# A change to a kernel

A Trainium2 kernel in raw Bass. Each change is traced through the code before it is run; then its result is given, and at the end why.

## The inputs

From the reference program:

~~~python
kernel_name = 'mk_flamingo_gated_d2_seqx_r8_3fe86b'
~~~

The reference program's inputs, by name, type and shape:

~~~text
x: float32 [16, 128, 256]
ctx_2048: float32 [16, 128, 256]
itok_BxS_0_1023: int32 [16, 128]
g_xattn: float32 [2]
g_ffn: float32 [2]
L0_xattn_ssm_kernel: float32 [16, 256]
L0_xattn_D: float32 [16]
L0_ffn_Wr: float32 [16, 256]
L0_ffn_bias: float32 [16]
L0_ffn_Wg: float32 [16, 256, 128]
L0_ffn_Wu: float32 [16, 256, 128]
L0_ffn_Wd: float32 [16, 128, 256]
L0_ffn_sWg: float32 [256, 128]
L0_ffn_sWu: float32 [256, 128]
L0_ffn_sWd: float32 [128, 256]
L1_xattn_W_kvc: float32 [256, 64]
L1_xattn_W_dq: float32 [256, 96]
L1_xattn_W_uq: float32 [96, 2048]
L1_xattn_W_qr: float32 [96, 1024]
L1_xattn_W_uk: float32 [64, 2048]
L1_xattn_W_kr: float32 [64, 64]
L1_xattn_W_uv: float32 [64, 2048]
L1_xattn_W_o: float32 [2048, 256]
L1_ffn_w1: float32 [682, 256]
L1_ffn_w3: float32 [682, 256]
L1_ffn_w2: float32 [256, 682]
~~~

## The kernel

This version passes the check below. Parts that the changes do not touch are left out, as marked.

~~~python
import concourse.bass as bass
from concourse import mybir
from contextlib import ExitStack
B, S, D = 16, 128, 256
NT = 16
DK = D // 128
E, I = 16, 128
NH0, HD0 = 16, 8
NB = 47
H, HD, KVC, QC, R = 16, 128, 64, 96, 64
HID = 682
NC = (HID + 127) // 128
LAST = HID - (NC - 1) * 128
NPAIR = HD0 * (HD0 + 1) // 2
PA = 21
PB = NPAIR - PA
LN_EPS = 1e-5
W_EPS = 1e-9
NEG = -1e30
LOOKBACK = 8
FFN_ROWS = (26, 27)
FFN_SCALE = 24
DVE_SUM = 256
EARLY = 10
UP_BANKS = ((0, 1), (3, 4))
DOWN_BANKS = ((2, 5), (0, 1), (3, 4), (6, 7))
PARTNER = [(i + 16) % 32 for i in range(32)]
SCALE = 1.0 / (HD + R) ** 0.5
C_ID, C_COS, C_SIN, C_K4 = 0, 128, 256, 384
C_TRI, C_THR, C_IOTA, C_BLK, C_UP = 512, 768, 784, 800, 800 + NB
C_J = C_UP + 128
C_B = C_J + HD0
C_TOK = C_B + B
NCF = C_TOK + NT
def flamingo_kernel(nc, x, ctxd, segT, gates, ssm, ssmD, WrT, rbias, Wg, Wu, Wd, sWg, sWu, sWd,
                    Wkvc, Wdq, WuqT, Wqr, WukT, Wkr, WuvT, Wo, w1T, w3T, w2T, constf, out):
    f32, bf16, i32, u32 = mybir.dt.float32, mybir.dt.bfloat16, mybir.dt.int32, mybir.dt.uint32
    ALU = mybir.AluOpType
    ACT = mybir.ActivationFunctionType
    AX = mybir.AxisListType.X
    def diag(d):
        return (d * HD0 - d * (d - 1) // 2) * B
    ctx = ExitStack()
    with ctx:
        def sb(name, shape, dt=f32):
            return ctx.enter_context(nc.sbuf_tensor(name, shape, dt))
        def sem(name):
            return ctx.enter_context(nc.semaphore(name))
# ... lines 49 to 54 left out
        X = sb("X", [128, NT, D])
        XN = sb("XN", [128, NT, D])
        CT = sb("CT", [128, DK, NT, 128])
        QT = sb("QT", [128, DK, NT, 128])
        WE = sb("WE", [128, (DK * E * 2 * I) + E * D])
        WGU = WE[:, 0:DK * E * 2 * I].rearrange("p (k e c) -> p k e c", k=DK, e=E)
        WD = WE[:, DK * E * 2 * I:].rearrange("p (e d) -> p e d", e=E)
# ... lines 62 to 67 left out
        WN = sb("WN", [QC, H // 2, 2, KVC])
        WRA = WE[0:QC, 9216:10240].rearrange("p (m a c) -> p m a c", m=H // 2, a=2)
        R2 = sb("R2", [128, 1536])
        CW = sb("CW", [128, H // 2, D])
        Wk2 = sb("Wk2", [128, DK, 2, KVC])
        Wkrs = sb("Wkrs", [KVC, R])
        Wdqs = sb("Wdqs", [128, DK, QC])
        st = sb("st", [128, NT, 6])
        mv = sb("mv", [128, NT, 2])
        rstd = sb("rstd", [128, NT])
        shift = sb("shift", [128, NT])
        mhalf = sb("mhalf", [128, NT])
        mone = sb("mone", [128, NT])
        second = sb("second", [128, NT])
        expsum = sb("expsum", [128, NT])
# ... lines 83 to 94 left out
        AR = sb("AR", [128, 15872])
        def ar(lo, n):
            return AR[:, lo:lo + n]
        T = ar(0, 4096).rearrange("p (h l) -> p h l", h=NH0)
# ... lines 99 to 105 left out
        RT = ar(6144, 2048)
        SG = 8192
# ... lines 108 to 129 left out
        Q = WE[:, 0:2048].rearrange("p (u h n) -> p u h n", u=2, h=2)
        P = WE[:, 2048:4096].rearrange("p (u i k) -> p u i k", u=2, i=8)
        PT = WE[:, 4096:6144].rearrange("p (u i k) -> p u i k", u=2, i=8)
        ra = WE[:, 6144:7168].rearrange("p (u n) -> p u n", u=2)
        rbm = WE[:, 7168:8192].rearrange("p (u n) -> p u n", u=2)
        CTf = CT[:, :, :, :].rearrange("p k t n -> p (k t n)")
        QTf = QT[:, :, :, :].rearrange("p k t n -> p (k t n)")
        OT = [v.rearrange("p (m b q) -> p m b q", m=H // 2, b=4) for v in (CTf, QTf)]
        xb = XNf[:, 0:1024].rearrange("p (b d) -> p b d", b=4)
        xbT = XNf[:, 1024:2048].rearrange("p (k n) -> p k n", k=DK)
        qc = [XNf[0:QC, 2048 + 512 * i:2560 + 512 * i] for i in range(2)]
# ... lines 141 to 157 left out
        rs = R2[:, 0:16].rearrange("p (u i) -> p u i", u=2)
        nm = R2[:, 16:32].rearrange("p (u i) -> p u i", u=2)
        ri = R2[:, 48:64].rearrange("p (u i) -> p u i", u=2)
        PSt = ctx.enter_context(nc.psum_tensor("PS", [128, 8, 512], f32))
        def bank(k, n=1):
            return PSt[:, k, :] if n == 1 else PSt[:, k:k + n, :]
        Xn = nc.dram_tensor("Xn", [NT * 128, D], f32, kind="Internal").ap()
        YG = nc.dram_tensor("YG", [NB * 128, D], f32, kind="Internal").ap()
        Z = nc.dram_tensor("Z", [NH0, 384], f32, kind="Internal").ap()
        Xm = nc.dram_tensor("Xm", [B, S, D], f32, kind="Internal").ap()
# ... lines 168 to 194 left out
        s.expsum = sem("expsum")
# ... lines 196 to 229 left out
        s.xn3_T = sem("xn3_T")
        s.qc_ready = sem("qc_ready")
        s.qc_sb = sem("qc_sb")
        s.proj_n = sem("proj_n")
        s.s_ready = sem("s_ready")
# ... lines 235 to 275 left out
        s.slots = sem("slots")
# ... lines 277 to 281 left out
        s.rope_read = sem("rope_read")
        s.proj = sem("proj")
        s.q_r = sem("q_r")
        s.p_norm = sem("p_norm")
        s.kr_w = sem("kr_w")
        s.kr_mul = sem("kr_mul")
        s.kr_ready = sem("kr_ready")
        s.xn4 = sem("xn4")
        s.split_lo = sem("split_lo")
        s.g_lo = sem("g_lo")
        s.mask = sem("mask")
        s.kr_sb = sem("kr_sb")
        s.scale_sb = sem("scale_sb")
        s.ternary = sem("ternary")
        s.scale_r = sem("scale_r")
        s.w_last = sem("w_last")
# ... lines 298 to 304 left out
        s.ln3_stats = sem("ln3_stats")
        s.rstd3 = sem("rstd3")
        s.d_stats = sem("d_stats")
        s.rstd4 = sem("rstd4")
        s.rope_mul = sem("rope_mul")
# ... lines 310 to 312 left out
        gat = [sem(f"gat{i}") for i in range(4)]
        ctx_in = [s.ctx0, s.ctx1, s.ctx2, s.ctx3]
        x_in = [s.x0, s.x1, s.x2, s.x3]
        yg_out = [s.yg0, s.yg1, s.yg2, s.yg3]
        block = ctx.enter_context(nc.Block())
        @block.sync
        def _(sp):
            def rows_in(c):
                sp.dma_start(X[:, 4 * c:4 * c + 4, :], x[:, 4 * c:4 * c + 4, :]).then_inc(x_in[c], 16)
            def context_in(c):
                sp.dma_start(CT[:, :, 4 * c:4 * c + 4, :], ctxd[:, :, 4 * c:4 * c + 4, :]).then_inc(ctx_in[c], 16)
            def toeplitz_in(c):
                src = bass.AP(Z.tensor, 384 * 4 * c, [[1, 128], [384, 4], [1, 256]])
                sp.dma_start(T[:, 4 * c:4 * c + 4, :], src).then_inc(toep[c], 16)
            sp.dma_start(dsb[:, :], ssmD.unsqueeze(1)).then_inc(s.ssm, 16)
            sp.wait_ge(s.zk_set, 1)
            sp.dma_start(zk[:, 127:383], ssm).then_inc(s.ssm, 16)
# ... lines 330 to 392 left out
        def _(act):
            act.dma_start(CT[:, :, 0:4, :], ctxd[:, :, 0:4, :]).then_inc(ctx_in[0], 16)
            act.dma_start(gt[:, :], gates.unsqueeze(0).to_broadcast([128, 4])).then_inc(s.small, 16)
            def normalise(t, signal):
                nc.scalar.activation(XN[:, t, :], X[:, t, :], ACT.Identity, bias=shift[:, t:t + 1],
                                     scale=rstd[:, t:t + 1]).then_inc(signal, 1)
            def squares(h):
                act.wait_ge(ctx_in[h // 4], 16)
                if h >= 2:
                    act.wait_ge(s.y_ready, h - 1)
                nc.scalar.activation(kv[:, h % 2, :, 0:HD0 * B], CT[:, :, h, :], ACT.Square).then_inc(s.kv_sq, 1)
# ... lines 404 to 419 left out
            def shared_parts(g):
                act.wait_ge(s.sh_up, g + 1)
                nc.scalar.activation(shs[:, g, :], bank(UP_BANKS[g % 2][0]), ACT.Silu)
                if g >= 2:
                    act.wait_ge(s.sh_h, g - 1)
                nc.scalar.activation(shu[:, g % 2, :], bank(UP_BANKS[g % 2][1]), ACT.Copy).then_inc(s.sh_copied, 1)
# ... lines 426 to 445 left out
            L = RT[:, 0:256]
            nc.scalar.activation(second[:, :], second[:, :], ACT.Exp)
            nc.scalar.activation(L, L, ACT.Exp).then_inc(s.exp_r, 1)
            for g in range(1, 4):
                shared_parts(g)
            for n in range(NB + 4):
                if n < NB:
# ... lines 453 to 455 left out
                    nc.scalar.activation(xgT[:, n % 2, :, :], bank(n % 2)[:, 0:256].rearrange("p (k t) -> p k t", k=DK),
                                         ACT.Copy).then_inc(s.xg_T, 1)
                m = n - 1
                if 0 <= m < NB:
# ... lines 460 to 467 left out
            def latent(g, c):
                if c < 2:
                    act.wait_ge(s.xn3_xp, 2 * g + c + 1)
                    nc.scalar.activation(xbT[:, :, c * 256:(c + 1) * 256], bank(4 if g else 4 + c).rearrange("p (k n) -> p k n", k=DK),
                                         ACT.Copy).then_inc(s.xn3_T, 1)
                else:
                    act.wait_ge(s.qc_ready, g + 1)
                    nc.scalar.activation(qc[g % 2], bank(4 if g else 6)[0:QC, :], ACT.Copy).then_inc(s.qc_sb, 1)
            def q_nope(u):
                act.wait_ge(s.proj_n, u + 1)
                if u >= 2:
                    act.wait_ge(s.s_ready, 2 * u - 2)
                nc.scalar.activation(Q[0:64, u % 2, 0, :], bank(2)[0:64, :], ACT.Copy)
                nc.scalar.activation(Q[64:128, u % 2, 1, :], bank(2)[64:128, :], ACT.Copy).then_inc(s.q_n, 1)
            act.wait_ge(s.ab_w, 8 * 16)
            nc.scalar.activation(Wkrs[:, :], Wkrs[:, :], ACT.Copy, scale=SCALE).then_inc(s.kr_w, 1)
            for c in range(4):
                act.wait_ge(s.kc_ready, c + 1)
                nc.scalar.activation(K01[0:64, :, 32 * c:32 * c + 32].rearrange("p b s -> p s b"),
                                     bank(c % 2)[0:64, :].rearrange("p (s b) -> p s b", b=B), ACT.Copy).then_inc(s.kc_sb, 1)
            for c in range(2):
                act.wait_ge(s.ab_ready, c + 1)
                nc.scalar.activation(WN[:, 4 * c:4 * c + 4, :, :], bank(4 + c)[0:QC, :].rearrange("p (m a c) -> p m a c", a=2, c=KVC),
                                     ACT.Copy, scale=SCALE).then_inc(s.ab_sb, 1)
            for c in range(4):
                act.wait_ge(s.cw_ready, c + 1)
                nc.scalar.activation(CW[:, 2 * c:2 * c + 2, :], bank(6 + c % 2).rearrange("p (m d) -> p m d", m=2),
                                     ACT.Copy).then_inc(s.cw_sb, 1)
            for c in range(2):
                act.wait_ge(s.kt_ready, c + 1)
                nc.scalar.activation(KVr[:, 8 * c:8 * c + 8, :], bank(6 + c).rearrange("p (b c) -> p b c", b=8), ACT.Copy).then_inc(s.kt_sb, 1)
            def split_rows(g, t):
                act.wait_ge(s.xn4_xp, 2 * g + t + 1)
                if g >= 2:
                    act.wait_ge(s.up_ready, NC * (g - 1))
                nc.scalar.activation(xp[g % 2][0][:, :, t * 256:(t + 1) * 256],
                                     bank(t if g else 4).rearrange("p (k n) -> p k n", k=DK), ACT.Copy).then_inc(s.split_hi, 1)
            for c in range(3):
                latent(0, c)
# ... lines 507 to 558 left out
        def _(pe):
# ... lines 560 to 562 left out
            def transpose_rows(u):
                pe.wait_ge(s.xn1, 2 * u + 2)
                if u >= 2:
                    pe.wait_ge(s.x_T, u - 1)
                for t in range(2):
                    for k in range(DK):
                        ins = tr(bank(6 + u % 2)[:, (2 * t + k) * 128:(2 * t + k + 1) * 128],
                                 XN[:, 2 * u + t, k * 128:(k + 1) * 128], ident)
                ins.then_inc(s.x_xp, 1)
# ... lines 572 to 606 left out
            def shared_up(g, c):
                if g >= 2:
                    pe.wait_ge(s.sh_copied, g - 1)
                for k in range(DK):
                    ins = mm(bank(UP_BANKS[g % 2][c]), sWgu[:, k, c, :], QT[:, k, 4 * g:4 * g + 4, :].rearrange("p t n -> p (t n)"),
                             start=(k == 0), stop=(k == DK - 1))
                if c:
                    ins.then_inc(s.sh_up, 1)
            def logits(lo, hi):
                for t in range(lo, hi):
                    for k in range(DK):
                        ins = mm(bank(2)[:, t * E:(t + 1) * E], QT[:, k, t, :], Wr[:, k, :], start=(k == 0), stop=(k == DK - 1))
                return ins
# ... lines 620 to 631 left out
            def shared_down(g):
                pe.wait_ge(s.sh_h, g + 1)
                for t in range(4):
                    ins = mm(bank(DOWN_BANKS[g][t // 2])[:, (t % 2) * 256:(t % 2 + 1) * 256], shs[:, g, t * 128:(t + 1) * 128], sWdn[:, :],
                             start=True, stop=True)
                ins.then_inc(s.sh_dn, 1)
            def turn_rows(t, b3, lo):
                for k in range(DK):
                    ins = tr(bank(b3)[:, lo + k * 128:lo + (k + 1) * 128], XN[:, t, k * 128:(k + 1) * 128], ident)
                return ins
# ... lines 642 to 687 left out
            def spread():
                pe.wait_ge(s.spread, 1)
                pe.wait_ge(s.h_ready, NB)
                for v in range(4):
                    ins = mm(bank(3)[:, v * B:(v + 1) * B], SP4[:, v, :], cf[:, C_B:C_B + B], start=True, stop=True)
                ins.then_inc(s.spread_ps, 1)
# ... lines 694 to 696 left out
            for n in range(NB + 3):
# ... lines 698 to 727 left out
                if 0 <= m < NB:
# ... lines 729 to 733 left out
                    mm(bank(6 + m % 2)[:, 0:D], hT[:, m % 2, :], WD[:, bass.ds(experts.pop(m), 1), :].rearrange("p e d -> p (e d)"),
                       start=True, stop=True).then_inc(s.y_blk, 1)
            spread()
            LATENT = (2, 4, 5)
            def latent(g, c):
                if g >= 2:
                    pe.wait_ge(s.res3, 8 * (g - 1) + LATENT[c] - 9)
                elif g == 1 and c == 0:
                    pe.wait_ge(s.qc_sb, 1)
                if c < 2:
                    pe.wait_ge(s.xn3, 4 * g + 2 * c + 2)
                    if c and g:
                        pe.wait_ge(s.xn3_T, 2 * g + c)
                    elif g:
                        pe.wait_ge(s.qc_ready, g)
                    for b in range(2):
                        for k in range(DK):
                            ins = tr(bank(4 if g else 4 + c)[:, k * 256 + b * 128:k * 256 + (b + 1) * 128], xb[:, 2 * c + b, k * 128:(k + 1) * 128], ident)
                    ins.then_inc(s.xn3_xp, 1)
                elif g == 0:
                    for n in range(2):
                        pe.wait_ge(s.xn3_T, n + 1)
                        for k in range(DK):
                            ins = mm(bank(6)[0:QC, n * 256:(n + 1) * 256], Wdqs[:, k, :], xbT[:, k, n * 256:(n + 1) * 256],
                                     start=(k == 0), stop=(k == DK - 1))
                    ins.then_inc(s.qc_ready, 1)
                else:
                    pe.wait_ge(s.xn3_T, 2 * g + 2)
                    for k in range(DK):
                        ins = mm(bank(4)[0:QC, :], Wdqs[:, k, :], xbT[:, k, :], start=(k == 0), stop=(k == DK - 1))
                    ins.then_inc(s.qc_ready, 1)
            def project(u):
                g, m = u // 8, u % 8
                if m == 0:
                    pe.wait_ge(s.qc_sb, g + 1)
                if u:
                    pe.wait_ge(s.q_n, u)
                    mm(bank(2), WN[:, m, :, :].rearrange("p a c -> p (a c)"), qc[g % 2], start=True, stop=True).then_inc(s.proj_n, 1)
                    pe.wait_ge(s.rope_read, u)
                mm(bank(3), WRA[:, m, :, :].rearrange("p a c -> p (a c)"), qc[g % 2], start=True, stop=True).then_inc(s.proj, 1)
                if u == 0:
                    mm(bank(2), WN[:, m, :, :].rearrange("p a c -> p (a c)"), qc[g % 2], start=True, stop=True).then_inc(s.proj_n, 1)
            def scores(u):
                g = u // 8
                pe.wait_ge(s.q_n, u + 1)
                for a, keys in enumerate((K01, K10)):
                    pe.wait_ge(s.q_r, 2 * u + a + 1)
                    if u >= 1:
                        pe.wait_ge(s.exp_done, 2 * u - 1 + a)
                    mm(bank(a), identb, maskb[:, 4 * g:4 * g + 4, :].rearrange("p b k -> p (b k)"), start=True, stop=False)
                    for b in range(4):
                        ins = mm(bank(a)[:, b * 128:(b + 1) * 128], Q[:, u % 2, a, b * 128:(b + 1) * 128], keys[:, 4 * g + b, :],
                                 start=False, stop=(b == 3))
                    ins.then_inc(s.s_ready, 1)
            def transpose_probs(u):
                pe.wait_ge(s.p_norm, u + 1)
                if u >= 1:
                    pe.wait_ge(s.pt_sb, u)
                for i in range(8):
                    ins = tr(bank(5 + i // 4)[:, (i % 4) * 128:(i % 4 + 1) * 128], P[:, u % 2, i, :], ident)
                ins.then_inc(s.p_xp, 1)
            def attend(u):
                g = u // 8
                pe.wait_ge(s.pt_sb, u + 1)
                if u >= 1:
                    pe.wait_ge(s.ot_ready, u)
                for b in range(4):
                    for a in range(2):
                        ins = mm(bank(7)[64 * a:64 * a + 64, b * 128:(b + 1) * 128], KVr[:, 4 * g + b, :], PT[:, u % 2, 4 * a + b, :],
                                 start=True, stop=True)
                ins.then_inc(s.pv_ready, 1)
            def out_piece(i, b3):
                g, b, half = i // 8, i % 8 // 2, i % 2
                pe.wait_ge(s.ot_ready, 8 * (g + 1))
                for m in range(H // 2):
                    ins = mm(bank(b3)[:, 0:128], OT[g % 2][:, m, b, :], CW[:, m, half * 128:(half + 1) * 128],
                             start=(m == 0), stop=(m == H // 2 - 1))
                ins.then_inc(s.op_ready, 1)
            def keys_rope(c):
                for half in range(2):
                    b = 8 * c + 4 * half
                    ins = mm(bank(c)[64 * half:64 * half + 64, :], Wkrs[:, :], K01[0:64, b:b + 4, :].rearrange("p b s -> p (b s)"),
                             start=True, stop=True)
                ins.then_inc(s.kr_ready, 1)
# ... lines 818 to 852 left out
            def rows(g, t):
                pe.wait_ge(s.xn4, 4 * g + 2 * t + 2)
                if g >= 2:
                    pe.wait_ge(s.split_lo, 2 * (g - 1) + t + 1)
                for b in range(2):
                    for k in range(DK):
                        ins = tr(bank(t if g else 4)[:, k * 256 + b * 128:k * 256 + (b + 1) * 128], x3n[:, 2 * t + b, k * 128:(k + 1) * 128], ident)
                ins.then_inc(s.xn4_xp, 1)
# ... lines 861 to 878 left out
            def down(g, b):
                pe.wait_ge(s.g_lo, NC * (g + 1))
                if g == 0 and b < 2:
                    pe.wait_ge(s.res3, 31 + b)
                else:
                    pe.wait_ge(s.yout, 4 * g + b - 1)
                for c in range(NC):
                    m = min(128, HID - c * 128)
                    for q, part in enumerate(gs[g % 2]):
                        ins = mm(bank(6 + b % 2)[:, 0:D], part[0:m, c, b * 128:(b + 1) * 128], w2q[0:m, c, :],
                                 start=(c == 0 and q == 0), stop=(c == NC - 1 and q == 1))
                ins.then_inc(s.dn_ready, 1)
            pe.wait_ge(s.ab_sb, 2)
            pe.wait_ge(s.kt_sb, 2)
            for c in range(3):
                latent(0, c)
            pe.wait_ge(s.qr_w, 16)
            project(0)
            project(1)
            pe.wait_ge(s.mask, 4)
            pe.wait_ge(s.kr_sb, 1)
            pe.wait_ge(s.kr_mul, 2)
            for u in range(34):
                g, m = u // 8, u % 8
                if u == 16:
                    pe.wait_ge(s.kr_sb, 2)
                if u < 32:
                    scores(u)
                if u + 2 < 32:
# ... lines 908 to 910 left out
                if u >= 10:
                    v = u - 1
                    if v // 8 < 3 and v % 8 in LATENT[0:2]:
                        pe.wait_ge(s.xn3_T, 2 * (v // 8 + 1) + LATENT.index(v % 8) + 1)
                    elif v // 8 < 3 and v % 8 == LATENT[2]:
                        pe.wait_ge(s.qc_sb, v // 8 + 2)
                    elif v == FFN_SCALE:
                        pe.wait_ge(s.scale_sb, 1)
# ... lines 919 to 969 left out
        def _(pool):
# ... lines 971 to 974 left out
            nc.gpsimd.memset(onesf[:, :], 1.0).then_inc(s.memsets, 1)
            pool.wait_ge(s.memsets, 1)
            done = [0]
            def rsqrt(lo, n, wait, value, signal, shifted=False):
                pool.wait_ge(wait, value)
                nc.gpsimd.tensor_scalar(rstd[:, lo:lo + n], mv[:, lo:lo + n, 1], LN_EPS, None, ALU.add).then_inc(s.pool, 1)
                done[0] += 1
                pool.wait_ge(s.pool, done[0])
                ins = tt(rstd[:, lo:lo + n], rstd[:, lo:lo + n], mhalf[:, lo:lo + n], ALU.pow)
                if not shifted:
                    ins.then_inc(signal, 1)
                    return
                ins.then_inc(s.pool, 1)
                nc.gpsimd.tensor_scalar(shift[:, lo:lo + n], mv[:, lo:lo + n, 0], -1.0, None, ALU.mult).then_inc(s.pool, 1)
                done[0] += 2
                pool.wait_ge(s.pool, done[0])
                tt(shift[:, lo:lo + n], shift[:, lo:lo + n], rstd[:, lo:lo + n], ALU.mult).then_inc(signal, n)
            def products(h):
                pool.wait_ge(ctx_in[h // 4], 16)
                if h == 2:
                    pool.wait_ge(s.kv_first, 1)
                if h >= 2:
                    pool.wait_ge(s.y_ready, h - 1)
                for d in range(1, HD0):
                    n = (HD0 - d) * B
                    ins = tt(kv[:, h % 2, :, diag(d):diag(d) + n], CT[:, :, h, 0:n], CT[:, :, h, d * B:], ALU.mult)
                ins.then_inc(s.kv_ready, 1)
# ... lines 1002 to 1012 left out
            def shared_product(g):
                pool.wait_ge(s.sh_copied, g + 1)
                tt(shs[:, g, :], shs[:, g, :], shu[:, g % 2, :], ALU.mult).then_inc(s.sh_h, 1)
            def chained(ins):
                ins.then_inc(s.pool, 1)
                done[0] += 1
                pool.wait_ge(s.pool, done[0])
# ... lines 1020 to 1046 left out
            pool.wait_ge(s.slotsB, 1)
            def gather(b):
                if b >= 4:
                    pool.wait_ge(s.res2, b - 3)
                for q in range(2):
                    pool.indirect_dma_start(out=gb[:, b % 4, q, :], out_offset=None, in_=YG,
                                            in_offset=bass.IndirectOffsetOnAxis(ap=slotB[:, q, b:b + 1], axis=0)).then_inc(gat[b % 4], 16)
            for b in range(4):
                gather(b)
            for b in range(4):
                rsqrt(b, 1, s.ln3_stats, b + 1, s.rstd3)
            for u in range(32):
                v = u - 2
                if 0 <= v < 24 and v % 8 < 4:
                    b = 4 * (v // 8 + 1) + v % 8
                    rsqrt(b, 1, s.ln3_stats, b + 1, s.rstd3)
                    pool.wait_ge(s.rstd3, b + 1)
                if v in (17, 25):
                    rsqrt(v // 8 * 4 - 8, 4, s.d_stats, v // 8 - 1, s.rstd4)
                    pool.wait_ge(s.rstd4, v // 8 - 1)
                pool.wait_ge(s.rope_mul, u + 1)
                if 1 <= u < 25 and (u - 1) % 8 < 4:
                    b = 4 * ((u - 1) // 8 + 1) + (u - 1) % 8
                    pool.wait_ge(gat[b % 4], 32 * (b // 4 + 1))
                if u >= 2:
                    pool.wait_ge(s.s_ready, 2 * u)
                tt(Q[64:128, u % 2, 0, :], ra[64:128, u % 2, :], rbm[64:128, u % 2, :], ALU.add).then_inc(s.q_r, 1)
                pool.wait_ge(s.q_r, 2 * u + 1)
                tt(Q[0:64, u % 2, 1, :], ra[0:64, u % 2, :], rbm[0:64, u % 2, :], ALU.add).then_inc(s.q_r, 1)
                pool.wait_ge(s.q_r, 2 * u + 2)
                if 0 <= v + 2 < 24 and (v + 2) % 8 < 4:
                    gather(4 * ((v + 2) // 8 + 1) + (v + 2) % 8)
            rsqrt(8, 4, s.d_stats, 3, s.rstd4)
            rsqrt(12, 4, s.d_stats, 4, s.rstd4)
        @block.vector
        def _(dve):
# ... lines 1083 to 1087 left out
            def link(ins):
                steps[0] += 1
                ins.then_inc(s.dve, 1)
                dve.wait_ge(s.dve, steps[0])
            def stats(t, wait_last, signal):
                link(nc.vector.bn_stats(st[:, t, :], X[:, t, :]))
                ins = nc.vector.bn_aggr(mv[:, t, :], st[:, t, :])
                if signal is not None:
                    ins.then_inc(signal, 1)
            def normalise(t, dst):
                return ts(dst, X[:, t, :], mv[:, t, 0:1], rstd[:, t:t + 1], ALU.subtract, ALU.mult)
            def both(first, step, n):
                (part, parts), (half, halves) = first.ap[0], first.ap[1]
                return bass.AP(first.tensor, first.offset, [[part, parts], [half, halves], [step, 2], [1, n]])
            nc.vector.memset(zk[:, :], 0.0).then_inc(s.zk_set, 1)
            dve.wait_ge(s.ssm, 32)
            tt(zk[:, 127:128], zk[:, 127:128], dsb[:, :], ALU.add).then_inc(s.zk_d, 1)
            for c in range(4):
                dve.wait_ge(x_in[c], 16)
# ... lines 1107 to 1119 left out
            L = RT[:, 0:256].rearrange("p (t e) -> p t e", t=NT)
# ... lines 1121 to 1124 left out
            def biased(lo, hi):
                return tt(L[:, lo:hi, :], bank(2)[:, lo * E:hi * E].rearrange("p (t e) -> p t e", e=E),
                          rb[:, :].unsqueeze(1).to_broadcast([128, hi - lo, E]), ALU.add)
            def largest(lo, hi):
                for t in range(lo, hi):
                    ins = nc.vector.max(top[:, t, :], L[:, t, :])
                return ins
            def indices(lo, hi):
                for t in range(lo, hi):
                    ins = nc.vector.max_index(idx[:, t, :], top[:, t, :], L[:, t, :])
                return ins
            def onehots(lo, hi):
                link(nc.vector.tensor_copy(idf[:, :, lo:hi].rearrange("p v t -> p t v"), idx[:, lo:hi, 0:2]))
                for v in range(2):
                    ins = tt(oh[:, v, lo:hi, :], idf[:, v, lo:hi].unsqueeze(2).to_broadcast([128, hi - lo, E]),
                             cf[:, C_IOTA:C_IOTA + E].unsqueeze(1).to_broadcast([128, hi - lo, E]), ALU.is_equal)
                return ins
# ... lines 1142 to 1194 left out
            def ob(ap):
                return ap.unsqueeze(2).to_broadcast([128, 16, 16])
            def mb(ap):
                return ap.unsqueeze(1).to_broadcast([128, 16, 16])
# ... lines 1199 to 1235 left out
            def shared_residual(g):
                dve.wait_ge(s.sh_dn, g + 1)
                for c in range(2):
                    t = 4 * g + 2 * c
                    ins = stt(X[:, t:t + 2, :], bank(DOWN_BANKS[g][c]).rearrange("p (t d) -> p t d", t=2), tg[:, 2:3],
                              X[:, t:t + 2, :], ALU.mult, ALU.add)
                ins.then_inc(s.sh_res, 1)
# ... lines 1243 to 1253 left out
            def mask(c, step):
                d = R2[:, 0:512].rearrange("p (b k) -> p b k", b=4)
                if step == 0:
                    link(tt(d, cf[:, C_K4:C_K4 + 128].unsqueeze(1).to_broadcast([128, 4, 128]),
                            segf[:, 4 * c:4 * c + 4].unsqueeze(2).to_broadcast([128, 4, 128]), ALU.subtract))
                elif step == 1:
                    link(tt(d, d, d, ALU.mult))
                else:
                    ts(maskb[:, 4 * c:4 * c + 4, :], d, (LOOKBACK / 2.0) ** 2, NEG, ALU.is_gt, ALU.mult).then_inc(s.mask, 1)
                    dve.wait_ge(s.mask, c + 1)
# ... lines 1264 to 1285 left out
            def combine(b):
                dve.wait_ge(gat[b % 4], 32 * (b // 4 + 1))
                if b == 0:
                    dve.wait_ge(s.xin, 8 * 16)
                link(stt(X[:, b, :], gb[:, b % 4, 0, :], wcB[:, 0, b:b + 1], X[:, b, :], ALU.mult, ALU.add))
                stt(X[:, b, :], gb[:, b % 4, 1, :], wcB[:, 1, b:b + 1], X[:, b, :], ALU.mult, ALU.add).then_inc(s.res2, 1)
                dve.wait_ge(s.res2, b + 1)
                stats(b, None, s.ln3_stats)
            def row(b):
                dve.wait_ge(s.rstd3, b + 1)
                if b >= 4:
                    dve.wait_ge(s.xn3_xp, 2 * (b // 4))
                normalise(b, xb[:, b % 4, :]).then_inc(s.xn3, 1)
            def rope(u):
                dve.wait_ge(s.proj, u + 1)
                if u >= 2:
                    dve.wait_ge(s.q_r, 2 * u - 2)
                for dst, w in ((rbm, sinT), (ra, cosT)):
                    ins = tt(dst[:, u % 2, :].rearrange("p (b s) -> p b s", b=4), bank(3).rearrange("p (b s) -> p b s", b=4),
                             w.unsqueeze(1).to_broadcast([128, 4, 128]), ALU.mult)
                ins.then_inc(s.rope_read, 1)
                dve.wait_ge(s.rope_read, u + 1)
                nc.vector.stream_shuffle(rbm[:, u % 2, :], rbm[:, u % 2, :], PARTNER).then_inc(s.rope_mul, 1)
            def residual(i, b3):
                b, half = 4 * (i // 8) + i % 8 // 2, i % 2
                dve.wait_ge(s.op_ready, i + 1)
                x_ = X[:, b, half * 128:(half + 1) * 128]
                stt(x_, bank(b3)[:, 0:128], tg[:, 1:2], x_, ALU.mult, ALU.add).then_inc(s.res3, 1)
                if half:
                    dve.wait_ge(s.res3, i + 1)
                    stats(b, None, s.d_stats if b % 4 == 3 else None)
            sc = small[:, 40:43]
            def scales():
                dve.wait_ge(s.scale_r, 1)
                ts(sc, bank(4)[:, 0:3], 1.0 / (HID * D), None, ALU.mult).then_inc(s.scale_sb, 1)
                dve.wait_ge(s.scale_sb, 1)
                link(ts(small[:, 43:46], sc, 0.5, None, ALU.mult))
                link(ts(small[:, 46:49], sc, -0.5, None, ALU.mult))
                link(nc.vector.reciprocal(small[:, 50:51], sc[:, 0:1]))
                link(ts(small[:, 50:51], small[:, 50:51], 0.5, None, ALU.mult))
                link(tt(small[:, 49:50], sc[:, 0:1], sc[:, 1:2], ALU.mult))
                link(tt(small[:, 49:50], small[:, 49:50], sc[:, 2:3], ALU.mult))
                link(ts(small[:, 49:50], small[:, 49:50], tg[:, 3:4], 2.0, ALU.mult, ALU.mult))
            def ternary(i, half):
                w, q, n = ((w1f, w1q, DK * HID), (w3f, w3q, DK * HID), (w2f, w2q, NC * D))[i]
                w, q = w.rearrange("p k n -> p (k n)"), q.rearrange("p k n -> p (k n)")
                low = wtmp[:, 0:n]
                if not half:
                    link(ts(low, w, small[:, 46 + i:47 + i], None, ALU.is_lt))
                    return
                stt(q, w, small[:, 43 + i:44 + i], low, ALU.is_gt, ALU.subtract).then_inc(s.ternary, 1)
                dve.wait_ge(s.ternary, i + 1)
            turned = [R2[:, 64 + 512 * z:576 + 512 * z] for z in range(2)]
            def keys_turn(c):
                dve.wait_ge(s.kr_ready, c + 1)
                for z, w in enumerate((cosT, sinT)):
                    ins = tt(turned[z].rearrange("p (b s) -> p b s", b=4),
                             bank(c).rearrange("p (b s) -> p b s", b=4), w.unsqueeze(1).to_broadcast([128, 4, 128]), ALU.mult)
                ins.then_inc(s.kr_mul, 1)
                dve.wait_ge(s.kr_mul, c + 1)
                link(nc.vector.stream_shuffle(turned[1], turned[1], PARTNER))
            def keys_add(c, half):
                b, k = 8 * c + 4 * half, 64 * half
                for lo, dst in ((64, K01), (0, K10)):
                    ins = tt(dst[lo:lo + 64, b:b + 4, :].rearrange("p b s -> p (b s)"), turned[0][k:k + 64, :],
                             turned[1][k:k + 64, :], ALU.add)
                if half:
                    ins.then_inc(s.kr_sb, 1)
                    dve.wait_ge(s.kr_sb, c + 1)
            def rows(g):
                dve.wait_ge(s.rstd4, g + 1)
                if g >= 1:
                    dve.wait_ge(s.xn4_xp, 2 * g)
                for b in range(4):
                    normalise(4 * g + b, x3n[:, b, :]).then_inc(s.xn4, 1)
            def split_rows(g, t):
                h = slice(t * 256, (t + 1) * 256)
                dve.wait_ge(s.split_hi, 2 * g + t + 1)
                tt(xp[g % 2][1][:, :, h], bank(t if g else 4).rearrange("p (k n) -> p k n", k=DK), xp[g % 2][0][:, :, h],
                   ALU.subtract).then_inc(s.split_lo, 1)
            def output(g, b, b3):
                dve.wait_ge(s.dn_ready, 4 * g + b + 1)
                stt(X[:, 4 * g + b, :], bank(b3)[:, 0:D], small[:, 49:50], X[:, 4 * g + b, :], ALU.mult, ALU.add).then_inc(s.yout, 1)
            dve.wait_ge(s.spread_ps, 1)
            nc.vector.tensor_copy(slotB[:, :, :], bank(3)[:, 0:2 * B].rearrange("p (v b) -> p v b", v=2))
# ... lines 1371 to 1373 left out
                dve.wait_ge(s.kc_ready, c + 1)
                nc.vector.tensor_copy(K10[64:128, :, 32 * c:32 * c + 32].rearrange("p b s -> p s b"),
                                      bank(c % 2)[64:128, :].rearrange("p (s b) -> p s b", b=B)).then_inc(s.kc10_sb, 1)
            keys_turn(0)
            combine(0)
            keys_add(0, 0)
            combine(1)
            keys_add(0, 1)
            combine(2)
            combine(3)
            for b in range(4):
                row(b)
            keys_turn(1)
            keys_add(1, 0)
            keys_add(1, 1)
            rope(0)
            rope(1)
            for u in range(34):
                if u < 32:
                    for a in range(2):
                        h = slice(4 * a, 4 * a + 4)
                        dve.wait_ge(s.s_ready, 2 * u + a + 1)
                        red(nm[:, u % 2, h], bank(a).rearrange("p (i k) -> p i k", i=4), AX, ALU.max, negate=True).then_inc(s.max_ready, 1)
                if u < 24 and u % 8 < 4:
                    combine(4 * (u // 8 + 1) + u % 8)
                if u == FFN_SCALE + 1:
                    scales()
# ... lines 1401 to 1403 left out
                    row(4 * ((u - 1) // 8 + 1) + (u - 1) % 8)
                if u == FFN_ROWS[0] - 1:
                    rows(0)
                if u + 2 < 32:
                    rope(u + 2)
                if u < 32:
                    dve.wait_ge(s.exp_done, 2 * u + 2)
                    link(nc.vector.reciprocal(ri[:, u % 2, :], rs[:, u % 2, :]))
                    tt(P[:, u % 2], P[:, u % 2], ri[:, u % 2, :].unsqueeze(2).to_broadcast([128, 8, 128]), ALU.mult).then_inc(s.p_norm, 1)
                if u == 19:
                    nc.vector.memset(w2f[:, NC - 1, :], 0.0).then_inc(s.w_abs, 1)
# ... lines 1415 to 1443 left out
_OUT = (B, S, D)
def _rotation_order():
    import numpy as np
    r = np.arange(R)
    return r % 16 + 16 * (r // 32) + R // 2 * (r % 32 // 16)
# ... lines 1449 to 1453 left out
    half = R // 2
# ... lines 1455 to 1468 left out
def kernel(x, ctx_2048, itok_BxS_0_1023, g_xattn, g_ffn, L0_xattn_ssm_kernel, L0_xattn_D, L0_ffn_Wr, L0_ffn_bias,
# ... lines 1470 to 1476 left out
    def t(a):
        return np.ascontiguousarray(np.asarray(a).T)
    def tiles(a):
        return np.ascontiguousarray(np.asarray(a).reshape(B, NH0, HD0, D).transpose(2, 0, 1, 3)).reshape(128, NT, D)
    def back(a, axis):
        a = np.asarray(a)
        halves = a.reshape(a.shape[:axis] + (DK, 128) + a.shape[axis + 1:])
        return np.ascontiguousarray(np.flip(halves, axis + 1)).reshape(a.shape)
# ... lines 1485 to 1495 left out
    for name, a in given.items():
        a = np.ascontiguousarray(a)
        arrays[f"in_{name}"] = a
        args.append(nc.dram_tensor(f"in_{name}", a.shape, mybir.dt.from_np(a.dtype), kind="ExternalInput").ap())
    args.append(nc.dram_tensor("out_0", _OUT, mybir.dt.float32, kind="ExternalOutput").ap())
# ... lines 1501 to 1504 left out
~~~

## The check

Each version is built for the chip and then run in the instruction-level simulator with its race detector on. The run must end, and the outputs must be finite and agree with the reference within bounds. A version can fail by a data race, a semaphore race, a deadlock, NaN or inf, wrong values, a read of memory that it has not written, or a refusal by the build. The simulator fills memory that was never written with NaN and refuses most reads of bytes that still belong to an earlier tile.

## Change 1, to the kernel above

~~~diff
--- before.py
+++ after.py
@@ -24,6 +24,7 @@
 EARLY = 10
 UP_BANKS = ((0, 1), (3, 4))
 DOWN_BANKS = ((2, 5), (0, 1), (3, 4), (6, 7))
+SUMS_DVE = (0, 1)
 PARTNER = [(i + 16) % 32 for i in range(32)]
 SCALE = 1.0 / (HD + R) ** 0.5
 C_ID, C_COS, C_SIN, C_K4 = 0, 128, 256, 384
@@ -158,6 +159,7 @@
         rs = R2[:, 0:16].rearrange("p (u i) -> p u i", u=2)
         nm = R2[:, 16:32].rearrange("p (u i) -> p u i", u=2)
         ri = R2[:, 48:64].rearrange("p (u i) -> p u i", u=2)
+        kr1 = WE[:, 8192:8704]
         PSt = ctx.enter_context(nc.psum_tensor("PS", [128, 8, 512], f32))
         def bank(k, n=1):
             return PSt[:, k, :] if n == 1 else PSt[:, k:k + n, :]
@@ -282,6 +284,7 @@
         s.rope_read = sem("rope_read")
         s.proj = sem("proj")
         s.q_r = sem("q_r")
+        s.q_rd = sem("q_rd")
         s.p_norm = sem("p_norm")
         s.kr_w = sem("kr_w")
         s.kr_mul = sem("kr_mul")
@@ -291,6 +294,9 @@
         s.g_lo = sem("g_lo")
         s.mask = sem("mask")
         s.kr_sb = sem("kr_sb")
+        s.kr1_sb = sem("kr1_sb")
+        s.qc_first = sem("qc_first")
+        s.qc_left = sem("qc_left")
         s.scale_sb = sem("scale_sb")
         s.ternary = sem("ternary")
         s.scale_r = sem("scale_r")
@@ -314,6 +320,10 @@
         ctx_in = [s.ctx0, s.ctx1, s.ctx2, s.ctx3]
         x_in = [s.x0, s.x1, s.x2, s.x3]
         yg_out = [s.yg0, s.yg1, s.yg2, s.yg3]
+        def rope_sums(u, a):
+            on_dve = u in SUMS_DVE
+            earlier = [v for v in range(u) if (v in SUMS_DVE) == on_dve]
+            return (s.q_rd if on_dve else s.q_r), 2 * len(earlier) + a + 1
         block = ctx.enter_context(nc.Block())
         @block.sync
         def _(sp):
@@ -470,9 +480,14 @@
                     act.wait_ge(s.xn3_xp, 2 * g + c + 1)
                     nc.scalar.activation(xbT[:, :, c * 256:(c + 1) * 256], bank(4 if g else 4 + c).rearrange("p (k n) -> p k n", k=DK),
                                          ACT.Copy).then_inc(s.xn3_T, 1)
+                elif g == 0:
+                    act.wait_ge(s.qc_first, 1)
+                    nc.scalar.activation(qc[0][:, 0:256], bank(6)[0:QC, 0:256], ACT.Copy).then_inc(s.qc_left, 1)
+                    act.wait_ge(s.qc_ready, 1)
+                    nc.scalar.activation(qc[0][:, 256:512], bank(7)[0:QC, 0:256], ACT.Copy).then_inc(s.qc_sb, 1)
                 else:
                     act.wait_ge(s.qc_ready, g + 1)
-                    nc.scalar.activation(qc[g % 2], bank(4 if g else 6)[0:QC, :], ACT.Copy).then_inc(s.qc_sb, 1)
+                    nc.scalar.activation(qc[g % 2], bank(4)[0:QC, :], ACT.Copy).then_inc(s.qc_sb, 1)
             def q_nope(u):
                 act.wait_ge(s.proj_n, u + 1)
                 if u >= 2:
@@ -496,6 +511,10 @@
             for c in range(2):
                 act.wait_ge(s.kt_ready, c + 1)
                 nc.scalar.activation(KVr[:, 8 * c:8 * c + 8, :], bank(6 + c).rearrange("p (b c) -> p b c", b=8), ACT.Copy).then_inc(s.kt_sb, 1)
+            act.wait_ge(s.kr_ready, 2)
+            nc.scalar.activation(kr1, bank(1), ACT.Copy).then_inc(s.kr1_sb, 1)
+            act.wait_ge(s.slots, 1)
+            nc.scalar.activation(expsum[:, :], second[:, :], ACT.Exp)
             def split_rows(g, t):
                 act.wait_ge(s.xn4_xp, 2 * g + t + 1)
                 if g >= 2:
@@ -750,13 +769,12 @@
                         for k in range(DK):
                             ins = tr(bank(4 if g else 4 + c)[:, k * 256 + b * 128:k * 256 + (b + 1) * 128], xb[:, 2 * c + b, k * 128:(k + 1) * 128], ident)
                     ins.then_inc(s.xn3_xp, 1)
-                elif g == 0:
-                    for n in range(2):
-                        pe.wait_ge(s.xn3_T, n + 1)
+                    if g == 0:
+                        pe.wait_ge(s.xn3_T, c + 1)
                         for k in range(DK):
-                            ins = mm(bank(6)[0:QC, n * 256:(n + 1) * 256], Wdqs[:, k, :], xbT[:, k, n * 256:(n + 1) * 256],
+                            ins = mm(bank(6 + c)[0:QC, 0:256], Wdqs[:, k, :], xbT[:, k, c * 256:(c + 1) * 256],
                                      start=(k == 0), stop=(k == DK - 1))
-                    ins.then_inc(s.qc_ready, 1)
+                        ins.then_inc(s.qc_ready if c else s.qc_first, 1)
                 else:
                     pe.wait_ge(s.xn3_T, 2 * g + 2)
                     for k in range(DK):
@@ -777,7 +795,7 @@
                 g = u // 8
                 pe.wait_ge(s.q_n, u + 1)
                 for a, keys in enumerate((K01, K10)):
-                    pe.wait_ge(s.q_r, 2 * u + a + 1)
+                    pe.wait_ge(*rope_sums(u, a))
                     if u >= 1:
                         pe.wait_ge(s.exp_done, 2 * u - 1 + a)
                     mm(bank(a), identb, maskb[:, 4 * g:4 * g + 4, :].rearrange("p b k -> p (b k)"), start=True, stop=False)
@@ -890,18 +908,19 @@
                 ins.then_inc(s.dn_ready, 1)
             pe.wait_ge(s.ab_sb, 2)
             pe.wait_ge(s.kt_sb, 2)
-            for c in range(3):
+            for c in range(2):
                 latent(0, c)
             pe.wait_ge(s.qr_w, 16)
+            pe.wait_ge(s.qc_left, 1)
             project(0)
             project(1)
             pe.wait_ge(s.mask, 4)
             pe.wait_ge(s.kr_sb, 1)
-            pe.wait_ge(s.kr_mul, 2)
+            pe.wait_ge(s.kr1_sb, 1)
             for u in range(34):
                 g, m = u // 8, u % 8
-                if u == 16:
-                    pe.wait_ge(s.kr_sb, 2)
+                if u and u % 8 == 0:
+                    pe.wait_ge(s.kr_sb, u // 8 + 1)
                 if u < 32:
                     scores(u)
                 if u + 2 < 32:
@@ -975,8 +994,11 @@
             nc.gpsimd.memset(onesf[:, :], 1.0).then_inc(s.memsets, 1)
             pool.wait_ge(s.memsets, 1)
             done = [0]
-            def rsqrt(lo, n, wait, value, signal, shifted=False):
+            def rsqrt(lo, n, wait, value, signal, shifted=False, added=False):
                 pool.wait_ge(wait, value)
+                if added:
+                    tt(rstd[:, lo:lo + n], rstd[:, lo:lo + n], mhalf[:, lo:lo + n], ALU.pow).then_inc(signal, 1)
+                    return
                 nc.gpsimd.tensor_scalar(rstd[:, lo:lo + n], mv[:, lo:lo + n, 1], LN_EPS, None, ALU.add).then_inc(s.pool, 1)
                 done[0] += 1
                 pool.wait_ge(s.pool, done[0])
@@ -1053,8 +1075,27 @@
                                             in_offset=bass.IndirectOffsetOnAxis(ap=slotB[:, q, b:b + 1], axis=0)).then_inc(gat[b % 4], 16)
             for b in range(4):
                 gather(b)
-            for b in range(4):
-                rsqrt(b, 1, s.ln3_stats, b + 1, s.rstd3)
+            for b in range(2):
+                rsqrt(b, 1, s.ln3_stats, b + 1, s.rstd3, added=True)
+            gather(4)
+            for b in range(2, 4):
+                rsqrt(b, 1, s.ln3_stats, b + 1, s.rstd3, added=True)
+            for b in range(5, 8):
+                gather(b)
+            def rope_sum(u):
+                pool.wait_ge(s.rope_mul, u + 1)
+                if u == 2:
+                    for b in range(4, 8):
+                        pool.wait_ge(gat[b % 4], 32 * 2)
+                if 9 <= u < 25 and (u - 1) % 8 < 4:
+                    b = 4 * ((u - 1) // 8 + 1) + (u - 1) % 8
+                    pool.wait_ge(gat[b % 4], 32 * (b // 4 + 1))
+                if u >= 2:
+                    pool.wait_ge(s.s_ready, 2 * u)
+                tt(Q[64:128, u % 2, 0, :], ra[64:128, u % 2, :], rbm[64:128, u % 2, :], ALU.add).then_inc(s.q_r, 1)
+                pool.wait_ge(*rope_sums(u, 0))
+                tt(Q[0:64, u % 2, 1, :], ra[0:64, u % 2, :], rbm[0:64, u % 2, :], ALU.add).then_inc(s.q_r, 1)
+                pool.wait_ge(*rope_sums(u, 1))
             for u in range(32):
                 v = u - 2
                 if 0 <= v < 24 and v % 8 < 4:
@@ -1064,17 +1105,9 @@
                 if v in (17, 25):
                     rsqrt(v // 8 * 4 - 8, 4, s.d_stats, v // 8 - 1, s.rstd4)
                     pool.wait_ge(s.rstd4, v // 8 - 1)
-                pool.wait_ge(s.rope_mul, u + 1)
-                if 1 <= u < 25 and (u - 1) % 8 < 4:
-                    b = 4 * ((u - 1) // 8 + 1) + (u - 1) % 8
-                    pool.wait_ge(gat[b % 4], 32 * (b // 4 + 1))
-                if u >= 2:
-                    pool.wait_ge(s.s_ready, 2 * u)
-                tt(Q[64:128, u % 2, 0, :], ra[64:128, u % 2, :], rbm[64:128, u % 2, :], ALU.add).then_inc(s.q_r, 1)
-                pool.wait_ge(s.q_r, 2 * u + 1)
-                tt(Q[0:64, u % 2, 1, :], ra[0:64, u % 2, :], rbm[0:64, u % 2, :], ALU.add).then_inc(s.q_r, 1)
-                pool.wait_ge(s.q_r, 2 * u + 2)
-                if 0 <= v + 2 < 24 and (v + 2) % 8 < 4:
+                if u not in SUMS_DVE:
+                    rope_sum(u)
+                if 8 <= v + 2 < 24 and (v + 2) % 8 < 4:
                     gather(4 * ((v + 2) // 8 + 1) + (v + 2) % 8)
             rsqrt(8, 4, s.d_stats, 3, s.rstd4)
             rsqrt(12, 4, s.d_stats, 4, s.rstd4)
@@ -1290,7 +1323,12 @@
                 link(stt(X[:, b, :], gb[:, b % 4, 0, :], wcB[:, 0, b:b + 1], X[:, b, :], ALU.mult, ALU.add))
                 stt(X[:, b, :], gb[:, b % 4, 1, :], wcB[:, 1, b:b + 1], X[:, b, :], ALU.mult, ALU.add).then_inc(s.res2, 1)
                 dve.wait_ge(s.res2, b + 1)
-                stats(b, None, s.ln3_stats)
+                if b >= 4:
+                    stats(b, None, s.ln3_stats)
+                    return
+                link(nc.vector.bn_stats(st[:, b, :], X[:, b, :]))
+                link(nc.vector.bn_aggr(mv[:, b, :], st[:, b, :]))
+                ts(rstd[:, b:b + 1], mv[:, b, 1:2], LN_EPS, None, ALU.add).then_inc(s.ln3_stats, 1)
             def row(b):
                 dve.wait_ge(s.rstd3, b + 1)
                 if b >= 4:
@@ -1299,13 +1337,19 @@
             def rope(u):
                 dve.wait_ge(s.proj, u + 1)
                 if u >= 2:
-                    dve.wait_ge(s.q_r, 2 * u - 2)
+                    dve.wait_ge(*rope_sums(u - 2, 1))
                 for dst, w in ((rbm, sinT), (ra, cosT)):
                     ins = tt(dst[:, u % 2, :].rearrange("p (b s) -> p b s", b=4), bank(3).rearrange("p (b s) -> p b s", b=4),
                              w.unsqueeze(1).to_broadcast([128, 4, 128]), ALU.mult)
                 ins.then_inc(s.rope_read, 1)
                 dve.wait_ge(s.rope_read, u + 1)
                 nc.vector.stream_shuffle(rbm[:, u % 2, :], rbm[:, u % 2, :], PARTNER).then_inc(s.rope_mul, 1)
+                if u in SUMS_DVE:
+                    dve.wait_ge(s.rope_mul, u + 1)
+                    if u >= 2:
+                        dve.wait_ge(s.s_ready, 2 * u - 2)
+                    for a, lo in ((0, 64), (1, 0)):
+                        tt(Q[lo:lo + 64, u % 2, a, :], ra[lo:lo + 64, u % 2, :], rbm[lo:lo + 64, u % 2, :], ALU.add).then_inc(s.q_rd, 1)
             def residual(i, b3):
                 b, half = 4 * (i // 8) + i % 8 // 2, i % 2
                 dve.wait_ge(s.op_ready, i + 1)
@@ -1337,10 +1381,15 @@
                 dve.wait_ge(s.ternary, i + 1)
             turned = [R2[:, 64 + 512 * z:576 + 512 * z] for z in range(2)]
             def keys_turn(c):
-                dve.wait_ge(s.kr_ready, c + 1)
+                if c:
+                    dve.wait_ge(s.kr1_sb, 1)
+                    dve.wait_ge(s.kr_sb, 2)
+                else:
+                    dve.wait_ge(s.kr_ready, 1)
+                src = kr1 if c else bank(0)
                 for z, w in enumerate((cosT, sinT)):
                     ins = tt(turned[z].rearrange("p (b s) -> p b s", b=4),
-                             bank(c).rearrange("p (b s) -> p b s", b=4), w.unsqueeze(1).to_broadcast([128, 4, 128]), ALU.mult)
+                             src.rearrange("p (b s) -> p b s", b=4), w.unsqueeze(1).to_broadcast([128, 4, 128]), ALU.mult)
                 ins.then_inc(s.kr_mul, 1)
                 dve.wait_ge(s.kr_mul, c + 1)
                 link(nc.vector.stream_shuffle(turned[1], turned[1], PARTNER))
@@ -1349,9 +1398,7 @@
                 for lo, dst in ((64, K01), (0, K10)):
                     ins = tt(dst[lo:lo + 64, b:b + 4, :].rearrange("p b s -> p (b s)"), turned[0][k:k + 64, :],
                              turned[1][k:k + 64, :], ALU.add)
-                if half:
-                    ins.then_inc(s.kr_sb, 1)
-                    dve.wait_ge(s.kr_sb, c + 1)
+                ins.then_inc(s.kr_sb, 1)
             def rows(g):
                 dve.wait_ge(s.rstd4, g + 1)
                 if g >= 1:
@@ -1374,26 +1421,25 @@
                 dve.wait_ge(s.kc_ready, c + 1)
                 nc.vector.tensor_copy(K10[64:128, :, 32 * c:32 * c + 32].rearrange("p b s -> p s b"),
                                       bank(c % 2)[64:128, :].rearrange("p (s b) -> p s b", b=B)).then_inc(s.kc10_sb, 1)
+            combine(0)
+            combine(1)
+            row(0)
+            combine(2)
+            row(1)
+            combine(3)
+            row(2)
+            row(3)
             keys_turn(0)
-            combine(0)
             keys_add(0, 0)
-            combine(1)
-            keys_add(0, 1)
-            combine(2)
-            combine(3)
-            for b in range(4):
-                row(b)
-            keys_turn(1)
-            keys_add(1, 0)
-            keys_add(1, 1)
             rope(0)
-            rope(1)
             for u in range(34):
                 if u < 32:
                     for a in range(2):
                         h = slice(4 * a, 4 * a + 4)
                         dve.wait_ge(s.s_ready, 2 * u + a + 1)
                         red(nm[:, u % 2, h], bank(a).rearrange("p (i k) -> p i k", i=4), AX, ALU.max, negate=True).then_inc(s.max_ready, 1)
+                if u == 0:
+                    rope(1)
                 if u < 24 and u % 8 < 4:
                     combine(4 * (u // 8 + 1) + u % 8)
                 if u == FFN_SCALE + 1:
@@ -1404,6 +1450,12 @@
                     row(4 * ((u - 1) // 8 + 1) + (u - 1) % 8)
                 if u == FFN_ROWS[0] - 1:
                     rows(0)
+                if u == 6:
+                    keys_add(0, 1)
+                if u == 13:
+                    keys_turn(1)
+                if u in (14, 15):
+                    keys_add(1, u - 14)
                 if u + 2 < 32:
                     rope(u + 2)
                 if u < 32:
~~~

### Trace

1. Hunks in order.
- Constants: `SUMS_DVE = (0, 1)`.
- `kr1 = WE[:, 8192:8704]`; semaphores `q_rd`, `kr1_sb`, `qc_first`, `qc_left`; helper `rope_sums`.
- ACT: latent(0,2) copies two halves from banks 6 and 7; bank 1 is copied to `kr1`; an `Exp` goes from `second` to `expsum`.
- PE: latent(0,c) transposes, then multiplies into bank 6+c; the scores waits, `kr_sb` waits and prologue change.
- Pool: `rsqrt(added=True)`, gathers 4 to 7 earlier, `rope_sum` only for u >= 2.
- DVE: `combine` adds epsilon for b < 4, `rope` sums for u in 0, 1, `keys_turn` and `keys_add` are spread out, the prologue is reordered, rope(1) moves into u = 0.

2. `rope_sums` counts. u=0: `q_rd` 1, 2. u=1: 3, 4. u=2: `q_r` with no earlier Pool u, so 1, 2. u=16: 14 earlier, so 29, 30. u=31: 59, 60. DVE adds four to `q_rd`; Pool adds two per u from 2 to 31, 60 in all. One engine raises each semaphore. `rope(2)` waits `q_rd` 2, `rope(3)` waits 4, `rope(4)` waits `q_r` 2, so `ra` and `rbm` are not rewritten before their readers end. No count is short in the printed users.

3. Does rope(1), moved behind the first maxima, block the tensor queue? project(0) raises `proj` to 1. project(1) needs `q_n` 1 and `rope_read` 1, both available after q_nope(0) and rope(0). scores(0) needs `q_rd` 1 and 2, from rope(0). The maxima then run, rope(1) finds `proj` 2 and raises `rope_read` 2 and `q_rd` 3 and 4. project(2) waits `q_n` 2 and `rope_read` 2, scores(1) waits `q_rd` 3. rope(2), at the end of DVE trip 0, waits `proj` 3. There is no cycle. The Exp loop on ACT is left out.

4. Is the DVE sum's operand read stale? `dve.wait_ge(s.rope_mul, u + 1)` follows the shuffle, and the multiplies were covered by `rope_read`. The two inputs start at the same partition, 64 then 0, so the quadrant hazard does not apply. Q slots 0 and 1 are fresh, and Pool's first rewrite of slot 0 at u=2 waits `s_ready` 4, beyond scores(0).

5. Latent query, group 0. PE c=0: `xn3` 2, transposes into bank 4, `xn3_xp` 1; it waits `xn3_T` 1, then bank 6, `qc_first`. c=1: `xn3` 4, bank 5, `xn3_xp` 2, `xn3_T` 2, bank 7, `qc_ready` 1. ACT copies `xbT` on `xn3_xp` 1 and 2, then the halves. Each matmul group has its own bank with start and stop, so no flags cross. Banks 6 and 7 were last drained by the `kt_sb` copies, and `pe.wait_ge(s.kt_sb, 2)` stands in front. Bank 7's next writer, attend(0), follows `pt_sb`, behind project's `qc_sb` 1. Bank 6's, transpose_probs(0), is equally behind. The PE loop is cut to `range(2)` while ACT keeps three; the third ACT call is met by the two increments.

6. Bank 1 and `kr1`. ACT waits `kr_ready` 2, copies bank 1 and raises `kr1_sb`; PE waits `kr1_sb` before scores(0) rewrites bank 1. Bank 0 is read by keys_turn(0), before keys_add(0,0) raises `kr_sb` 1, which PE waits for. `kr1` covers columns 8192 to 8704: `rbm` ends at 8192 and WRA begins at 9216, so these two views do not meet it. Those bytes were WD experts; their last matmuls precede keys_rope on PE, whose matmuls complete in program order. Other views in left-out lines cannot be judged.

7. Could ACT's new wait on `kr_ready` 2 deadlock? keys_rope is defined before the PE prologue and its calls are left out. The printed PE code from `pe.wait_ge(s.ab_sb, 2)` up to the u loop has none, so the calls appear to precede the latents. They would need only earlier ACT and DVE copies.

8. Key rotation spread. `kr_sb`: 1 before the loop, 2 at u=6, 3 at u=14, 4 at u=15. PE waits 2, 3 and 4 at u=8, 16 and 24, for batches 4 to 7, 8 to 11 and 12 to 15. Each is produced at an earlier DVE trip. `turned` must survive to u=6, then from 13 to 15; it lies in R2 columns 64 to 1088, and `rs`, `nm`, `ri` end at 64. `dve.wait_ge(s.kr_sb, 2)` guards its rewrite by keys_turn(1). Mask scratch in R2 0 to 512 would spoil it only if a mask step ran in that span; the mask calls are left out, but PE needs `mask` 4 before scores(0), and no mask call appears in the printed prologue between keys_turn(0) and the loop.

9. LN3. combine(0..3) links bn_stats and bn_aggr, writes var + eps to `rstd`, and signals `ln3_stats`. Pool raises it to `mhalf` and signals `rstd3`. `row(b)` waits `rstd3` b+1. For b >= 4 the old path remains and adds epsilon once. Neither path doubles it.

10. Gathers. Pool order: rsqrt 0 and 1, gather(4) on `res2` 1, rsqrt 2 and 3, gathers 5 to 7 on `res2` 2 to 4. DVE order is combine 0, 1, row 0, combine 2, row 1, combine 3; row 1 needs `rstd3` 2, already issued ahead of the gathers. combine(4) at u=0 waits `gat[0]` 64. Pool u=2 does rsqrt(4) before rope_sum(2), so row(4) at u=1 is served. `gather(8)` comes at u=8 on `res2` 5, and the guard `8 <= v + 2` prevents a second gather of 4 to 7. Each slot is refilled only after its combine.

11. Removed order: rows 0 to 3 now write `xb` (XN columns 0 to 1024) without the earlier `kr_ready` 1 wait. If attention weights sat there, PE could still be reading them. The XN views of lines 141 to 157 are left out, so this remains open and unproved.

12. `expsum` and `second`: the `Exp` follows `act.wait_ge(s.slots, 1)`; the producer of `slots` is left out. Nothing printed reads `expsum` afterwards, and the result looks like a table preload.

13. Weighing: the visible counters, banks and reuses all close. The riskiest new access is ACT's `kr1` copy with its late DVE read, closed by `pe.wait_ge(s.kr1_sb, 1)` and `dve.wait_ge(s.kr1_sb, 1)`. The remaining doubt is a data race through unseen aliases of XN, WE or R2. The forecast is a pass.

Verdict before the run: it passes the check (chance of passing: 75 in 100).

### Result

The version deadlocked.

~~~text
DeadlockException: Deadlock detected!
simulate(): machine quiescent with 15 timeline(s) still parked — deadlock:
  Core 0: PE is stuck at I-5725 (EventSemaphore, just before kernel.py:827): kr_sb (Sem223) is 4 and must be >= 5. Everything found on this core that adds to it has run; DVE I-8539 (TensorTensor, kernel.py:1399) is the last in program order.
  Core 0: SP is stuck at I-185 (DMACopy, kernel.py:400): yout (Sem136) is 0 and 
~~~

## Trying a fix

The message, cut after the start of its `SP` line, has PE waiting for `kr_sb` at 5 or more while it is 4; every increment found has run, the last at a `TensorTensor` on DVE. `keys_add` runs four times, for (0, 0), (0, 1), (1, 0) and (1, 1), and each call adds one, so 4 is the final total. The PE loop is `range(34)`; its last two trips drain the pipeline without scores. The new guard `if u and u % 8 == 0:` holds at 8, 16, 24 and also at 32, where `u // 8 + 1` is 5. Step 8 counted only the first three. A repair has to limit the wait to trips that call `scores(u)`. A fifth increment would mark no keys, so the guard is the place. The `rope_sums` waits in `scores` already stand behind `u < 32`.

~~~diff
--- before.py
+++ after.py
@@ -920,5 +920,5 @@
             for u in range(34):
                 g, m = u // 8, u % 8
-                if u and u % 8 == 0:
+                if 0 < u < 32 and u % 8 == 0:
                     pe.wait_ge(s.kr_sb, u // 8 + 1)
                 if u < 32:
~~~

The waits left ask for 2, 3 and 4 at trips 8, 16 and 24, and DVE supplies them at trips 6, 14 and 15. Trips 32 and 33 read no new keys, so nothing loses its guard. PE had reached trip 32, which speaks for the earlier counts. The remaining risk is a fault in the tail, or a race or wrong value through views in left-out lines, that the stop hid. A pass is the likelier result. Chance of passing: 86 in 100.

The patched version passed the check.

The run confirms that four increments are enough for the waits at trips 8, 16 and 24, and that trips 32 and 33 end with correct outputs; the patched version was not run on a chip. That these two trips read no rotated keys rests partly on left-out lines of the loop: in the printed PE code the loop reads `K01` and `K10` only through `scores`, and the race detector found nothing against it. The patch cures the fault: it drops one wait that guarded no read, and takes back no part of the change. Moving the wait inside `if u < 32:`, ahead of `scores(u)`, would mend it equally.

## Why change 1 failed

The rule that decides the case, from the code and the message, is that a wait above a semaphore's total of increments never ends. The Trainium skill's page on debugging hangs names unsatisfiable semaphore waits as a cause, so a chip would hang too (not run).

Before the change, the wait stood under `if u == 16:`, a single trip well before the drain, and asked for a count that the two calls of `keys_add` with `half` set supplied.

The trace in hindsight. Step 8 went wrong. It listed "PE waits 2, 3 and 4 at u=8, 16 and 24" and stopped there, as if the loop ended with the last scores at u = 31. It had the total of increments in hand and did not set it against the target of the last trip at which the new test is true.

Step 13's "the visible counters, banks and reuses all close" was false for the same reason. The trace's counts of `q_rd` and `q_r` in step 2 hold on recounting: Pool gives 60 over u = 2 to 31.

The accesses doubted in steps 6, 8 and 11, through possibly overlapping views of WE, R2 and XN, are the same in the patched version, which differs only in the one condition, so the check found no fault in them.

To carry over. When the condition or the target of a wait depends on the loop index, evaluate it over every trip of the loop, drain trips included, and compare the largest target with the total of the increments that can reach the semaphore.
